# A change to a kernel

A Trainium2 kernel in Tile for eight cores. Each change is traced through the code before it is run; then its result is given, and at the end why.

## The inputs

From the reference program:

~~~python
kernel_name = 'mk_seq_postln_d1_jaxref_r8_d7400a'
~~~

The reference program's inputs, by name, type and shape, before any split over the cores:

~~~text
L0_attn_x: bfloat16 [4, 512, 128]
L0_attn_qkv_w: bfloat16 [384, 128]
L0_attn_qkv_b: bfloat16 [384]
L0_attn_fc_w: bfloat16 [128, 128]
L0_attn_fc_b: bfloat16 [128]
L0_ffn_w1_w: bfloat16 [512, 128]
L0_ffn_w1_s: bfloat16 [512]
L0_ffn_w2_w: bfloat16 [512, 128]
L0_ffn_w2_s: bfloat16 [512]
L0_ffn_h1_w: bfloat16 [512, 512]
L0_ffn_h1_s: bfloat16 [512]
L0_ffn_h2_w: bfloat16 [512, 512]
L0_ffn_h2_s: bfloat16 [512]
L0_ffn_w3_w: bfloat16 [128, 512]
L0_ffn_w3_s: bfloat16 [128]
~~~

## The kernel

This version passes the check below.

~~~python
import contextlib
import math
import concourse.bass as bass
import concourse.tile as tile
from concourse import mybir
from concourse.libnrt import ArmIdentity
from concourse.kernels.custom_comms.operand import get_peer_info
AF = mybir.ActivationFunctionType
OP = mybir.AluOpType
AX = mybir.AxisListType
ENG = mybir.EngineType
F32 = mybir.dt.float32
BF = mybir.dt.bfloat16
SCALE = 8 ** -0.5
EPS = 1e-5
SHIFT = 70.0 / SCALE
ARMS = 128
GROW = 1.0234375
L_MIN = 1e-34
def input_shard_spec():
    batch = ("core_a", "core_b")
    spec = {"L0_attn_x": (batch, None, None)}
    for n in ("w1", "w2"):
        spec[f"L0_ffn_{n}_w"] = (batch, None)
        spec[f"L0_ffn_{n}_s"] = (batch,)
    for n in ("h1", "h2"):
        spec[f"L0_ffn_{n}_w"] = (batch, "hbm")
        spec[f"L0_ffn_{n}_s"] = (batch,)
    return spec
def _rank_addr(arm, r):
    want = arm.logical - arm.logical % 8 + r
    for k in range(ARMS):
        a = ArmIdentity(k, n=ARMS)
        if a.logical == want and a.pa.rid == arm.pa.rid:
            return a.pa
    raise ValueError(want)
def kernel(tc, ins, outs):
    nc = tc.nc
    out = outs[0]
    with tc.sbuf_pool(name="cst", bufs=1) as cst, tc.sbuf_pool(name="wrk", bufs=2) as wrk, \
            tc.sbuf_pool(name="pp", bufs=1) as pp, \
            tc.psum_pool(name="ps", bufs=2) as ps:
        order = {ENG.PE, ENG.Activation, ENG.DVE, ENG.Pool, ENG.SP}
        k = _Kernel(tc, nc, ins, cst, wrk, ps, pp)
        with contextlib.ExitStack() as spool:
            k.pss = spool.enter_context(tc.psum_pool(name="pss", bufs=2))
            with tc.manual_schedule(engines=order):
                k.start()
                k.front()
            with tc.manual_schedule(engines={ENG.Activation}):
                k.attend()
                spool.close()
                k.clear()
                with tc.collective(replica_groups=[list(range(8))], shared_outs=[k.every[:]], sems=1) as cc, \
                        tc.psum_pool(name="pst", bufs=4, reuse_waits="tile") as k.pst:
                    k.cc = cc
                    k.tail()
        o2 = out[:, :, :].rearrange("b (r p t) e -> p (b r) t e", r=2, p=128)
        nc.sync.dma_start(out=o2[:, 0], in_=k.mine[:])
        nc.sync.dma_start(out=o2[:, 1:8], in_=k.every[:, 1:8])
class _Kernel:
    def __init__(self, tc, nc, ins, cst, wrk, ps, pp):
        self.tc, self.nc, self.ins, self.cst, self.wrk, self.ps, self.pp = tc, nc, ins, cst, wrk, ps, pp
    def c(self, shape, name, dt=BF):
        return self.cst.tile(shape, dt, name=name)
    def ld(self, eng, shape, name, src):
        t = self.c(shape, name)
        eng.dma_start(out=t[:], in_=src)
        return t
    def start(self):
        nc, ins, g, v = self.nc, self.ins, self.nc.gpsimd, self.nc.vector
        self.hb = nc.tensor.partition_id() % 2
        x = ins["L0_attn_x"]
        self.xk = self.ld(nc.sync, [128, 2, 2, 128], "xk", x[0, :, :].rearrange("(h p t) d -> p h t d", h=2, p=128))
        self.wn = self.ld(nc.scalar, [96, 4, 128], "wn", ins["L0_attn_qkv_w"][:, :].rearrange("(c p) d -> p c d", p=96))
        nc.scalar.preload_act_table_set("natural_log_exp_and_others")
        col = lambda n: ins[n].rearrange("(p o) -> p o", p=128)
        self.brow0 = self.ld(nc.sync, [1, 384], "brow0", ins["L0_attn_qkv_b"].rearrange("(o e) -> o e", o=1))
        self.raw = self.c([128, 768], "raw")
        self.sraw = self.c([128, 4], "sraw")
        o = 0
        for i, n in enumerate(("w1", "w2", "h1", "h2")):
            w = ins[f"L0_ffn_{n}_w"]
            nc.sync.dma_start(out=self.raw[:, o:o + w.shape[1]], in_=w[:, :])
            o += w.shape[1]
        for i, n in enumerate(("w1", "w2", "h1", "h2")):
            nc.sync.dma_start(out=self.sraw[:, i:i + 1], in_=col(f"L0_ffn_{n}_s"))
        self.s3 = self.ld(nc.sync, [128, 1], "s3", col("L0_ffn_w3_s"))
        self.n3 = self.ld(nc.sync, [128, 512], "n3", ins["L0_ffn_w3_w"][:, :])
        self.vb = self.c([128, 1], "vb")
        nc.sync.dma_start(out=self.vb[:], in_=ins["L0_attn_qkv_b"].rearrange("(h s j) -> h j s", s=3, j=8)[:, :, 2])
        self.fcw = self.ld(nc.sync, [128, 128], "fcw", ins["L0_attn_fc_w"][:, :])
        self.fcb = self.ld(nc.sync, [128, 1], "fcb", col("L0_attn_fc_b"))
        self.zz = self.c([128, 512], "zz")
        v.memset(self.zz[:], 0.0)
        self.wTp = self.c([128, 2, 8, 32], "wTp")
        v.memset(self.wTp[:], 0.0)
        self.bpad = self.c([1, 8, 32], "bpad")
        v.memset(self.bpad[:], 0.0)
        v.memset(self.bpad[:, :, 16:18], -SHIFT)
        self.one1 = self.c([1, 128], "one1")
        v.memset(self.one1[:], 1.0)
        self.every = self.c([128, 8, 2, 128], "every")
        self.mine = self.c([128, 2, 128], "mine")
        self.x1T = self.c([128, 256], "x1T")
        self.r2 = [self.c([128, 2, 256], f"r2{i}") for i in range(2)]
        self.pt3 = [self.c([128, 1024], f"p{i}") for i in range(3)]
        self.ident = ident = self.c([128, 128], "ident")
        g.memset(ident[:], 0.0)
        hm = self.hm = self.c([128, 4, 2], "hm", F32)
        g.memset(hm[:], 1.0)
        spr = self.c([128, 4, 2], "spr", F32)
        g.memset(spr[:], 0.0)
        self.selN = self.c([128, 4, 32], "selN")
        g.memset(self.selN[:], 0.0)
        g.affine_select(out=ident[:], in_=ident[:], compare_op=OP.not_equal, fill=1.0, base=0,
                        pattern=[[-1, 128]], channel_multiplier=1)
        g.affine_select(out=hm[:], in_=hm[:], compare_op=OP.is_ge, fill=0.0, base=0,
                        pattern=[[-32, 4], [-8, 2]], channel_multiplier=1)
        g.affine_select(out=hm[:], in_=hm[:], compare_op=OP.is_ge, fill=0.0, base=7,
                        pattern=[[32, 4], [8, 2]], channel_multiplier=-1)
        g.affine_select(out=spr[:], in_=spr[:], compare_op=OP.not_equal, fill=1.0, base=-16,
                        pattern=[[-32, 4], [-1, 2]], channel_multiplier=1)
        g.tensor_scalar(self.selN[:, :, 16:18], hm[:], GROW, None, op0=OP.mult)
        self.tiny = self.c([128, 1], "tiny", F32)
        g.memset(self.tiny[:], 1e-30)
        self.eps = self.c([128, 1], "eps", F32)
        g.memset(self.eps[:], EPS)
        self.onesc = self.c([128, 1], "onesc")
        g.memset(self.onesc[:], 1.0)
        self.lm = self.c([128, 3], "lm", F32)
        self.lrow = self.c([1, 16, 9], "lrow")
        g.memset(self.lrow[:], 0.0)
        g.memset(self.lrow[:, :, 8:9], 1e-37)
        self.nhalf = self.c([128, 1], "nhalf", F32)
        g.memset(self.nhalf[:], -0.5)
        self.vaug = self.c([128, 4, 16, 9], "vaug")
        g.memset(self.vaug[:, :, :, 8:9], 1.0)
        hs = self.c([128, 8], "hs")
        g.tensor_tensor(hs[:], hm[:].rearrange("p g j -> p (g j)"), spr[:].rearrange("p g j -> p (g j)"), op=OP.add)
        self.mk = self.c([128, 8, 128], "mk")
        g.tensor_copy(self.mk[:], hs[:].unsqueeze(2).to_broadcast([128, 8, 128]))
        self.kneg = self.c([128, 1], "kneg", F32)
        v.tensor_reduce(out=self.kneg[:], in_=spr[:].rearrange("p g j -> p (g j)"), axis=AX.X, op=OP.add, negate=True)
    def dummy(self, k, n=256):
        for _ in range(k):
            self.nc.tensor.matmul(self.dm[:, 0:n], lhsT=self.zz[:, 0:128], rhs=self.zz[:, 0:n], start=True, stop=True)
    def front(self):
        nc, ps, wrk, v, a, pe = self.nc, self.ps, self.wrk, self.nc.vector, self.nc.scalar, self.nc.tensor
        ident, wTp, vaug = self.ident, self.wTp, self.vaug
        self.dmk = None
        self.sp, self.pt, self.o, self.ab, self.on, self.y, self.oT, self.x1 = {}, {}, {}, {}, {}, {}, {}, {}
        self.dm = ps.tile([128, 512], F32, name="dm", tag="o")
        pe.matmul(self.dm[:, 0:256], lhsT=self.zz[:, 0:128], rhs=self.zz[:, bass.ds(self.hb * 256, 256)], start=True, stop=True)
        self.dummy(3)
        xp = ps.tile([128, 512], BF, name="xp", tag="m")
        for i in range(4):
            pe.transpose(xp[:, i * 128:(i + 1) * 128], self.xk[:, i // 2, i % 2, :], ident[:])
        self.xT = xT = self.c([128, 576], "xT")
        v.memset(xT[:, 512:576], 0.0)
        v.tensor_copy(xT[:, 0:512], xp[:])
        a.copy(self.bpad[:, :, 0:16].rearrange("o h (a j) -> o h a j", a=2),
               self.brow0[:].rearrange("o (h a s j) -> o s h a j", a=2, s=3, j=8)[:, 0])
        wp = [ps.tile([128, 192], BF, name="wp0", tag="m"), self.pss.tile([128, 192], BF, name="wp1", tag="s")]
        for i in range(4):
            pe.transpose(wp[i // 2][:, 96 * (i % 2):96 * (i % 2) + 96], self.wn[:, i, :], ident[0:96, 0:96])
        qp0 = ps.tile([128, 258], F32, name="qp0", tag="o")
        for i in range(2):
            pe.matmul(qp0[:, 256 + i:257 + i], lhsT=self.bpad[:, 4 * i:4 * i + 4].rearrange("o g r -> o (g r)"),
                      rhs=self.one1[:, 0:1], start=True, stop=True)
        wpv = [w[:].rearrange("d (h a s j) -> d s h a j", a=2, s=3, j=8) for w in wp]
        wto = lambda q, i: wTp[:, q, 4 * i:4 * i + 4, 0:16].rearrange("d h (a j) -> d h a j", a=2)
        v.tensor_copy(wto(1, 0), wpv[0][:, 1])
        a.copy(wto(0, 0), wpv[0][:, 0])
        v.tensor_copy(wto(1, 1), wpv[1][:, 1])
        v.tensor_copy(wto(0, 1), wpv[1][:, 0])
        bcol = self.bcol = self.c([128, 2], "bcol", F32)
        v.tensor_copy(bcol[:], qp0[:, 256:258])
        wTv = self.c([128, 128], "wTv")
        for i in range(2):
            a.copy(wTv[:, 64 * i:64 * i + 64].rearrange("d (h j) -> d h j", j=8),
                   wp[i][:].rearrange("d (h s j) -> d s h j", s=3, j=8)[:, 2])
        kT = self.kT = [self.c([128, 512], f"kT{i}") for i in range(2)]
        qm = self.qm = [[self.c([128, 2, 4, 128], f"qm{i}{t}") for t in range(2)] for i in range(2)]
        selN = self.selN[:].rearrange("p g r -> p (g r)")
        def projk(i, dst):
            pe.matmul(dst, lhsT=wTp[:, 1, 4 * i:4 * i + 4].rearrange("d g r -> d (g r)"), rhs=xT[:, 0:512], start=True, stop=True)
        def projq(i, dst):
            pe.matmul(dst, lhsT=wTp[:, 0, 4 * i:4 * i + 4].rearrange("d g r -> d (g r)"),
                      rhs=xT[:, bass.ds(self.hb * 256, 256)], start=True, stop=True)
        def qfin(i, t, src, ct):
            xq = wrk.tile([128, 128], BF, name=f"xq{i}{t}", tag="xq")
            if i == 0:
                v.scalar_tensor_tensor(out=xq[:], in0=src, scalar=bcol[:, 0:1], in1=ct, op0=OP.add, op1=OP.add)
            else:
                v.tensor_tensor(xq[:], src, ct, op=OP.add)
            for hq in range(2):
                v.tensor_tensor(qm[i][t][:, hq], xq[:].unsqueeze(1).to_broadcast([128, 4, 128]),
                                self.mk[:, 4 * hq:4 * hq + 4], op=OP.mult)
        qsq = [self.c([128, 256], f"qsq{i}") for i in range(2)]
        ksq = [self.c([128, 512], f"ksq{i}") for i in range(2)]
        k2 = [self.c([128, 1], f"k2{i}", F32) for i in range(2)]
        kp = self.pss.tile([128, 2, 512], F32, name="kp", tag="s")
        projk(0, kp[:, 0])
        projq(0, qp0[:, 0:256])
        vp = self.pss.tile([128, 2, 512], F32, name="vp", tag="s")
        projk(1, vp[:, 1])
        kn = ps.tile([128, 512], F32, name="kn0", tag="m")
        for w in (slice(0, 256), slice(256, 512)):
            a.activation(ksq[0][:, w], kp[:, 0, w], AF.Square)
            pe.matmul(kn[:, w], lhsT=selN, rhs=ksq[0][:, w], start=True, stop=True)
        a.activation(qsq[0][:], qp0[:, 0:256], AF.Square, bias=bcol[:, 0:1])
        a.activation(kT[0][:], kp[:, 0], AF.Identity, bias=self.kneg[:])
        qn0 = ps.tile([128, 256], F32, name="qn0", tag="m")
        pe.matmul(qn0[:], lhsT=selN, rhs=qsq[0][:], start=True, stop=True)
        v.tensor_reduce(out=k2[0][:], in_=kn[:], axis=AX.X, op=OP.max)
        v.tensor_scalar(kT[1][:], vp[:, 1], self.kneg[:], None, op0=OP.add)
        qp1 = ps.tile([128, 256], F32, name="qp1", tag="m")
        projq(1, qp1[:])
        self.dummy(2)
        for kt in range(4):
            pe.matmul(vp[:, 0, kt * 128:(kt + 1) * 128], lhsT=xT[:, kt * 128:(kt + 1) * 128], rhs=wTv[:], start=True, stop=True)
        lq = [self.c([128, 128], f"lq{t}", F32) for t in range(2)]
        ct = [self.c([128, 128], f"ct{t}") for t in range(2)]
        for t in range(2):
            a.activation(lq[t][:], qn0[:, 128 * t:128 * t + 128], AF.Ln, bias=self.tiny[:], scale=k2[0][:])
            a.activation(ct[t][:], lq[t][:], AF.Exp, scale=0.5)
        a.copy(vaug[:, :, :, 0:8], vp[:, 0].rearrange("p (k h j) -> p k h j", k=4, j=8))
        a.activation(ksq[1][:], kT[1][:], AF.Square)
        self.consts2()
        self.dummy(2)
        self.wprep()
        qfin(0, 0, qp0[:, 0:128], ct[0][:])
        self.S(0)
        self.S(1)
        self.oinit(0)
        self.wevac()
        qs1 = self.c([128, 256], "qs1", F32)
        v.tensor_scalar(qs1[:], qp1[:], bcol[:, 1:2], None, op0=OP.add)
        v.tensor_tensor(qsq[1][:], qs1[:], qs1[:], op=OP.mult)
        kn1 = ps.tile([128, 512], F32, name="kn1", tag="m")
        pe.matmul(kn1[:], lhsT=selN, rhs=ksq[1][:], start=True, stop=True)
        qn1 = ps.tile([128, 256], F32, name="qn1", tag="m")
        pe.matmul(qn1[:], lhsT=selN, rhs=qsq[1][:], start=True, stop=True)
        v.tensor_reduce(out=k2[1][:], in_=kn1[:], axis=AX.X, op=OP.max)
        qk1 = self.c([128, 256], "qk1", F32)
        v.tensor_scalar(qk1[:], qn1[:], k2[1][:], 1e-30, op0=OP.mult, op1=OP.add)
        qfin(0, 1, qp0[:, 128:256], ct[1][:])
        self.share()
        self.attend = lambda: self._attend(locals_)
        locals_ = dict(qfin=qfin, qk1=qk1, qs1=qs1)
    def _attend(self, d):
        ps, v, a, pe = self.ps, self.nc.vector, self.nc.scalar, self.nc.tensor
        qfin, qk1, qs1 = (d[n] for n in "qfin qk1 qs1".split())
        ct1 = self.c([128, 256], "ct1")
        def guard_s1():
            a.activation(qk1[:], qk1[:], AF.Ln)
            a.activation(ct1[:], qk1[:], AF.Exp, scale=0.5)
        def qfin1(t):
            return lambda: qfin(1, t, qs1[:, 128 * t:128 * t + 128], ct1[:, 128 * t:128 * t + 128])
        acts = {2: guard_s1}
        fill = {
            2: [qfin1(0)], 3: [self.fcprep], 4: [qfin1(1)], 5: [self.bprep], 6: [self.w3prep],
            8: [lambda: self.ypre(0)], 9: [lambda: self.norm(0), lambda: self.low(0)],
            10: [lambda: self.onT(0)], 11: [lambda: self.fc(0), lambda: self.ln1(0), lambda: self.norm(1), lambda: self.low(1)],
            12: [lambda: self.onT(1)], 13: [lambda: self.ypre(1), lambda: self.fc(1), lambda: self.ln1(1)],
            14: [lambda: self.x1t(0), lambda: self.keep(1)],
        }
        with self.tc.manual_schedule(engines={ENG.PE, ENG.Activation}):
            for n in range(16):
                self.EX(n)
                if n in acts:
                    acts[n]()
                if n + 2 < 16:
                    self.S(n + 2)
                self.AV(n)
                for f in fill.get(n, []):
                    f()
    def tail(self):
        a = self.nc.scalar
        a.preload_act_table_set("gelu_and_others")
        self.norm(2)
        self.x1t(1)
        self.ypre(2)
        self.onT(2)
        self.fc(2)
        self.low(2)
        self.l12(0)
        self.flag()
        def late():
            with self.tc.high_priority():
                self.ln1(2)
                self.x1t(2)
        g0 = self.glu(0, late)
        p0 = self.hl(0, "h1", g0)
        self.l12(1)
        g1 = self.glu(1)
        r0 = self.gelu(0, "h1", p0)
        p1 = self.hl(1, "h1", g1)
        p0 = self.hl(0, "h2", r0)
        r1 = self.gelu(1, "h1", p1)
        self.gelu(0, "h2", p0)
        p1 = self.hl(1, "h2", r1)
        f0 = self.fin(0)
        self.gelu(1, "h2", p1)
        self.ln2(0, f0)
        self.count()
        f1 = self.fin(1)
        self.ln2(1, f1)
        self.redo()
        self.send()
    def clear(self):
        e = self.every[:].rearrange("p r t d -> p (r t d)")
        self.nc.gpsimd.tensor_scalar(e[:, 0:512], self.allw[:, 7, 0:512], 0.0, None, op0=OP.mult)
        for w in range(1, 4):
            self.nc.gpsimd.tensor_copy(e[:, 512 * w:512 * w + 512], e[:, 0:512])
    def flag(self):
        nc, wrk, ps = self.nc, self.wrk, self.ps
        cp = ps.tile([1, 1], F32, name="cp", tag="m")
        ok = wrk.tile([128, 3], BF, name="ok", tag="ok")
        nc.vector.tensor_scalar(ok[:], self.lm[:], L_MIN, None, op0=OP.is_ge)
        for t in range(3):
            nc.tensor.matmul(cp[:], lhsT=self.onesc[:], rhs=ok[:, t:t + 1], start=(t == 0), stop=(t == 2))
        self.cnt = wrk.tile([1, 1], mybir.dt.int32, name="cnt", tag="cnt")
        nc.vector.tensor_copy(self.cnt[:], cp[:])
    def count(self):
        engines = [ENG.PE, ENG.Activation, ENG.DVE, ENG.Pool]
        self.good = self.nc.values_load(self.cnt[0:1, 0:1], engines=engines, min_val=0, max_val=384)
    def redo(self):
        tc, nc, wrk = self.tc, self.nc, self.wrk
        mine2 = self.c([128, 2, 128], "mine2")
        with tc.If(self.good < 384):
            for t in range(3):
                self.exact(t)
                self.norm(t, paired=False)
                self.ypre(t)
                self.onT(t, paired=False)
                self.fc(t)
                self.lnx(t, self.y[t], "a")
                self.diag(t, self.rx)
                nc.vector.tensor_copy(self.x1[t][:], self.y[t][:, 0:128])
                self.x1t(t)
            for t in range(2):
                self.l12(t)
                r = self.gelu(t, "h1", self.hl(t, "h1", self.glu(t)))
                self.gelu(t, "h2", self.hl(t, "h2", r))
            for t in range(2):
                f = self.fin(t)
                self.lnx(t, f, "b")
                nc.vector.tensor_scalar(mine2[:, t], f[:, 0:128], self.rx[:], None, op0=OP.mult)
            nc.gpsimd.tensor_copy(self.mine[:], mine2[:])
    def lnx(self, t, y, nm):
        nc, wrk = self.nc, self.wrk
        j2 = wrk.tile([128, 129], BF, name=f"xj{nm}{t}", tag="j2")
        self.rx = wrk.tile([128, 1], F32, name=f"rx{nm}{t}", tag="rs")
        nc.scalar.activation(j2[:], y[:], AF.Square, scale=128 ** -0.5, accum_out=self.rx[:])
        nc.scalar.activation(self.rx[:], self.rx[:], AF.Ln)
        nc.scalar.activation(self.rx[:], self.rx[:], AF.Exp, scale=-0.5)
    def exact(self, t):
        nc, wrk, pe, v = self.nc, self.wrk, self.nc.tensor, self.nc.vector
        o = self.o[t] = self.ps.tile([128, 512], F32, name=f"xo{t}", tag="o")
        ov = o[:, 0:144].rearrange("p (h j) -> p h j", j=9)
        for st in range(2):
            qp = self.ps.tile([128, 128], F32, name=f"xqp{t}{st}", tag="m")
            pe.matmul(qp[:], lhsT=self.wTp[:, 0, 4 * st:4 * st + 4].rearrange("d g r -> d (g r)"),
                      rhs=self.xT[:, bass.ds(self.hb * 256 + self.off[t], 128)], start=True, stop=True)
            qs = wrk.tile([128, 128], BF, name=f"xqs{t}{st}", tag="xqs")
            v.tensor_scalar(qs[:], qp[:], self.bcol[:, st:st + 1], SCALE, op0=OP.add, op1=OP.mult)
            qh = wrk.tile([128, 8, 128], BF, name=f"xqh{t}{st}", tag="xqh")
            v.tensor_tensor(qh[:], qs[:].unsqueeze(1).to_broadcast([128, 8, 128]),
                            self.hm[:].rearrange("p g j -> p (g j)").unsqueeze(2).to_broadcast([128, 8, 128]), op=OP.mult)
            for i in range(0, 8, 2):
                nm = wrk.tile([128, 2], F32, name=f"xm{t}{st}{i}", tag="xm")
                p = wrk.tile([128, 2, 512], BF, name=f"xp{t}{st}{i}", tag="xp")
                tp = self.pst.tile([128, 2, 4, 128], BF, name=f"xt{t}{st}{i}", tag="t")
                pT = wrk.tile([128, 2, 4, 128], BF, name=f"xpT{t}{st}{i}", tag="xpT")
                for j in range(2):
                    s = self.pst.tile([128, 512], F32, name=f"xs{t}{st}{i}{j}", tag="t")
                    pe.matmul(s[:], lhsT=qh[:, i + j], rhs=self.kT[st][:], start=True, stop=True)
                    v.tensor_reduce(out=nm[:, j:j + 1], in_=s[:], axis=AX.X, op=OP.max, negate=True)
                    nc.scalar.activation(p[:, j], s[:], AF.Exp, bias=nm[:, j:j + 1])
                    for k in range(4):
                        pe.transpose(tp[:, j, k], p[:, j, 128 * k:128 * k + 128], self.ident[:])
                v.tensor_copy(pT[:], tp[:])
                for j in range(2):
                    h = 8 * st + i + j
                    for k in range(4):
                        pe.matmul(ov[:, h], lhsT=pT[:, j, k], rhs=self.vaug[:, k, h], start=(k == 0 and h == 0),
                                  stop=(k == 3), skip_group_check=True)
    def consts2(self):
        g, s = self.nc.gpsimd, self
        s.cen = s.c([128, 128], "cen")
        g.tensor_scalar(s.cen[:], s.ident[:], 1.0 / 128, None, op0=OP.subtract)
        s.cen2 = s.c([128, 128], "cen2")
        g.tensor_scalar(s.cen2[:], s.cen[:], 2.0, None, op0=OP.mult)
        s.wt = {}
        f = s.c([128, 4], "sf", F32)
        g.tensor_copy(f[:], s.sraw[:])
        s.ws = s.c([128, 768], "ws")
        for i, (lo, hi) in enumerate(((0, 128), (128, 256), (256, 512), (512, 768))):
            g.tensor_scalar(s.ws[:, lo:hi], s.raw[:, lo:hi], f[:, i:i + 1], 0.5 if i == 1 else 1.0, op0=OP.mult, op1=OP.mult)
        f3 = s.c([128, 1], "sf3", F32)
        g.tensor_copy(f3[:], s.s3[:])
        s.w3s = s.c([128, 512], "ws3")
        g.tensor_scalar(s.w3s[:], s.n3[:], f3[:], None, op0=OP.mult)
        s.dup = s.c([128, 64], "dup")
        g.tensor_tensor(s.dup[:], s.ident[:, 0:64], s.ident[:, 64:128], op=OP.add)
        s.onz = [s.c([128, 16, 8], f"onz{i}") for i in range(2)]
        s.oTz = [s.c([128, 128], f"oTz{i}") for i in range(2)]
        for z in s.onz + s.oTz:
            g.memset(z[:], 0.0)
    def wprep(self):
        nc = self.nc
        p = self.ps.tile([128, 5, 128], BF, name="pw", tag="m")
        nc.tensor.transpose(p[:, 0], self.ws[:, bass.ds(self.hb * 128, 128)], self.ident[:])
        for i in range(4):
            nc.tensor.transpose(p[:, 1 + i], self.ws[:, 256 + 128 * i:384 + 128 * i], self.ident[:])
        self.myw = self.c([128, 640], "myw")
        self.pw = p
    def wevac(self):
        self.nc.vector.tensor_copy(self.myw[:], self.pw[:].rearrange("p i f -> p (i f)"))
    def share(self):
        tc = self.tc
        self.allw = self.c([128, 8, 640], "allw")
        with tc.collective(replica_groups=[list(range(8))], shared_outs=[self.allw[:]], sems=1) as cc:
            cc.remote_dma_broadcast_einops(self.allw[:], self.myw[:], remote_sem=cc.sems[0], repeat="R p f -> S p R f")
            cc.wait_inc(cc.sems[0], 16, acquire=[self.allw[:]])
    def w12(self, i, c):
        return self.allw[:, 2 * c + i, 0:128]
    def wh(self, name, k, c):
        o = (128 if name == "h1" else 384) + 128 * (k % 2)
        return self.allw[:, 2 * c + k // 2, o:o + 128]
    off = (0, 128, 192)
    col = (slice(0, 128), slice(128, 192), slice(192, 256))
    batch = (slice(0, 192), slice(192, 256))
    chunks = [(0, 0, h, k) for h in (0, 1) for k in (0, 1)] + [(1, 0, 0, 0), (1, 0, 0, 1)] + \
        [(0, 1, h, k) for h in (0, 1) for k in (0, 1)] + [(t, st, 0, k) for t, st in ((1, 1), (2, 0), (2, 1)) for k in (0, 1)]
    def S(self, n):
        t, st, hq, kp = self.chunks[n]
        sp = self.sp[n] = self.pss.tile([128, 1024], F32, name=f"s{n}", tag="s")
        qm = self.qm[st]
        for kk in range(2):
            k0 = (2 * kp + kk) * 128
            dst = sp[:, 512 * kk:512 * kk + 512]
            if t == 0:
                rhs = qm[0][:, hq]
                dst = dst.rearrange("p (h q) -> p h q", h=4)
            else:
                o = self.off[t] - 128
                rhs = qm[1][:].rearrange("p a g q -> p (a g) q")[:, :, o:o + 64]
                dst = dst.rearrange("p (h q) -> p h q", h=8)
            self.nc.tensor.matmul(dst, lhsT=self.kT[st][:, k0:k0 + 128], rhs=rhs, start=True, stop=True)
    def EX(self, n):
        self.pt[n] = self.pt3[n % 3]
        self.nc.scalar.activation(self.pt[n][:], self.sp[n][:], AF.Exp, scale=SCALE)
    def oinit(self, t):
        self.o[t] = self.ps.tile([128, 512], F32, name=f"o{t}", tag="o")
        self.nc.tensor.matmul(self.o[t][:, 0:144], lhsT=self.one1[:, 0:128], rhs=self.lrow[:].rearrange("o h j -> o (h j)"),
                              start=True, stop=False, skip_group_check=True)
    def keep(self, k):
        if self.dmk is None:
            self.dmk = self.ps.tile([128, 512], F32, name="dmk", tag="o")
        for _ in range(k):
            self.nc.tensor.matmul(self.dmk[:], lhsT=self.zz[:, 0:128], rhs=self.zz[:], start=True, stop=True)
    def AV(self, n):
        t, st, hq, kp = self.chunks[n]
        if t not in self.o:
            self.oinit(t)
        ov = self.o[t][:, 0:144].rearrange("p (h j) -> p h j", j=9)
        step = 2 if t else 1
        for kk in range(2):
            for i in range(4):
                h = 8 * st + 4 * hq + step * i
                kt = 2 * kp + kk
                q0 = 512 * kk + 128 * i
                self.nc.tensor.matmul(ov[:, h:h + step], lhsT=self.pt[n][:, q0:q0 + 128], rhs=self.vaug[:, kt, h:h + step],
                                      start=False, stop=(kt == 3), skip_group_check=True)
    def fcprep(self):
        nc, ps = self.nc, self.ps
        fp = ps.tile([128, 128], F32, name="fp", tag="m")
        nc.tensor.matmul(fp[:], lhsT=self.fcw[:], rhs=self.cen[:], start=True, stop=True)
        fcT = self.wt["fc"] = self.c([128, 128], "fcT")
        nc.vector.tensor_copy(fcT[:], fp[:])
    def bprep(self):
        nc, ps = self.nc, self.ps
        bp = ps.tile([1, 128], F32, name="bp", tag="m")
        nc.tensor.matmul(bp[:], lhsT=self.vb[:], rhs=self.wt["fc"][:], start=True, stop=False)
        nc.tensor.matmul(bp[:], lhsT=self.fcb[:], rhs=self.cen[:], start=False, stop=True)
        self.brow = self.c([1, 128], "brow")
        nc.vector.tensor_copy(self.brow[:], bp[:])
    def w3prep(self):
        nc = self.nc
        p = self.ps.tile([128, 4, 128], F32, name="p3", tag="m")
        w3 = self.w3s
        for k in range(4):
            nc.tensor.matmul(p[:, k], lhsT=w3[:, 128 * k:128 * k + 128], rhs=self.cen[:], start=True, stop=True)
        w = self.wt["3"] = self.c([128, 4, 128], "T3")
        nc.vector.tensor_copy(w[:], p[:])
    def norm(self, t, paired=True):
        nc, wrk = self.nc, self.wrk
        ov = self.o[t][:, 0:144].rearrange("p (h j) -> p h j", j=9)
        rc = wrk.tile([128, 16, 1], F32, name=f"rc{t}", tag="rc")
        nc.vector.reciprocal(rc[:], ov[:, :, 8:9])
        if t and paired:
            on = self.on[t] = self.onz[t - 1]
            for i in range(2):
                r = slice(64 * i, 64 * i + 64)
                nc.vector.tensor_tensor(on[r, i::2], ov[r, i::2, 0:8], rc[r, i::2].to_broadcast([64, 8, 8]), op=OP.mult)
        else:
            on = self.on[t] = wrk.tile([128, 16, 8], BF, name=f"on{t}", tag="on")
            nc.vector.tensor_tensor(on[:], ov[:, :, 0:8], rc[:].to_broadcast([128, 16, 8]), op=OP.mult)
    def low(self, t):
        ov = self.o[t][:, 0:144].rearrange("p (h j) -> p h j", j=9)
        self.nc.vector.tensor_reduce(out=self.lm[:, t:t + 1], in_=ov[:, :, 8], axis=AX.X, op=OP.min)
    def ypre(self, t):
        nc, ps = self.nc, self.ps
        y = self.y[t] = ps.tile([128, 129], F32, name=f"y{t}", tag="m")
        nc.vector.memset(y[:, 128:129], (128 * EPS) ** 0.5)
        nc.tensor.matmul(y[:, 0:128], lhsT=self.xT[:, bass.ds(self.hb * 256 + self.off[t], 128)], rhs=self.cen2[:],
                         start=True, stop=False)
        nc.tensor.matmul(y[:, 0:128], lhsT=self.one1[:, 0:128], rhs=self.brow[:], start=False, stop=False)
    def onT(self, t, paired=True):
        nc, wrk, ps = self.nc, self.wrk, self.ps
        on = self.on[t][:].rearrange("p h j -> p (h j)")
        if t and paired:
            tp = ps.tile([128, 64], F32, name=f"tp{t}", tag="m")
            nc.tensor.matmul(tp[:], lhsT=on, rhs=self.dup[:], start=True, stop=True)
            self.oT[t] = self.oTz[t - 1]
            nc.vector.tensor_copy(self.oT[t][:, 0:64], tp[:])
        else:
            tp = ps.tile([128, 128], BF, name=f"tp{t}", tag="m")
            nc.tensor.transpose(tp[:], on, self.ident[:])
            self.oT[t] = wrk.tile([128, 128], BF, name=f"oT{t}", tag="oT")
            nc.vector.tensor_copy(self.oT[t][:], tp[:])
    def fc(self, t):
        self.nc.tensor.matmul(self.y[t][:, 0:128], lhsT=self.oT[t][:], rhs=self.wt["fc"][:], start=False, stop=True)
    def rstd(self, t, y, nm):
        nc, wrk = self.nc, self.wrk
        j2 = wrk.tile([128, 129], BF, name=f"j{nm}{t}", tag="j2")
        ss = wrk.tile([128, 1], F32, name=f"ss{nm}{t}", tag="ss")
        nc.scalar.activation(j2[:], y[:], AF.Square, scale=128 ** -0.5, accum_out=ss[:])
        rs = wrk.tile([128, 1], F32, name=f"rs{nm}{t}", tag="rs")
        nc.gpsimd.tensor_tensor(rs[:], ss[:], self.nhalf[:], op=OP.pow)
        ys = wrk.tile([128, 128], BF, name=f"ys{nm}{t}", tag="ys")
        nc.scalar.copy(ys[:], y[:, 0:128])
        return rs, ys
    def diag(self, t, rs):
        self.x1[t] = self.wrk.tile([128, 128], BF, name=f"ys{t}", tag="ys")
        self.dg = self.wrk.tile([128, 128], BF, name=f"dg{t}", tag="dg")
        self.nc.vector.tensor_scalar(self.dg[:], self.ident[:], rs[:], None, op0=OP.mult)
    def ln1(self, t):
        nc, wrk = self.nc, self.wrk
        if t < 2:
            st = wrk.tile([128, 6], F32, name=f"st{t}", tag="st")
            nc.vector.bn_stats(st[:], self.y[t][:, 0:128])
            mv = wrk.tile([128, 2], F32, name=f"mv{t}", tag="mv")
            nc.vector.bn_aggr(mv[:], st[:])
            rs = wrk.tile([128, 1], F32, name=f"rs{t}", tag="rs")
            nc.gpsimd.tensor_scalar(mv[:, 1:2], mv[:, 1:2], EPS, None, op0=OP.add)
            nc.gpsimd.tensor_tensor(rs[:], mv[:, 1:2], self.nhalf[:], op=OP.pow)
            ys = wrk.tile([128, 128], BF, name=f"ys{t}", tag="ys")
            nc.vector.tensor_copy(ys[:], self.y[t][:, 0:128])
        else:
            rs, ys = self.rstd(t, self.y[t], "a")
        self.diag(t, rs)
        self.x1[t] = ys
    def x1t(self, t):
        nc, ps, w = self.nc, self.ps, 64 if t else 128
        tp = ps.tile([128, 128], F32, name=f"xtp{t}", tag="m")
        nc.tensor.matmul(tp[:, 0:w], lhsT=self.x1[t][:], rhs=self.dg[:, 0:w], start=True, stop=True)
        nc.vector.tensor_copy(self.x1T[:, self.col[t]], tp[:, 0:w])
    def l12(self, t):
        w = self.batch[t].stop - self.batch[t].start
        a = [self.pst.tile([128, 2, w], F32, name=f"a{t}{hf}", tag="t") for hf in range(2)]
        if t == 0:
            b = [self.pst.tile([128, 2, w], F32, name=f"b{t}{hf}", tag="t") for hf in range(2)]
            b = [x[:] for x in b]
        else:
            b = self.ps.tile([128, 4, w], F32, name=f"b{t}", tag="m")
            b = [b[:, 0:2], b[:, 2:4]]
        for i, dst, hf in ((0, a[0], 0), (0, a[1], 1), (1, b[0], 0), (1, b[1], 1)):
            for c in range(2):
                self.nc.tensor.matmul(dst[:, c], lhsT=self.w12(i, 2 * hf + c), rhs=self.x1T[:, self.batch[t]], start=True, stop=True)
        self.ab[t] = a, b, w
    def glu(self, t, hook=None):
        nc, wrk = self.nc, self.wrk
        a, b, w = self.ab[t]
        new = lambda n, hf, dt: wrk.tile([128, 2, w], dt, name=f"{n}{t}{hf}", tag=f"{n}{hf}{t}")
        th = [new("th", hf, F32) for hf in range(2)]
        u, bs, gt = ([new(n, hf, BF) for hf in range(2)] for n in ("u", "bs", "g"))
        def tanh(hf):
            nc.scalar.activation(th[hf][:], a[hf][:], AF.Tanh, scale=0.5)
        def side(hf):
            nc.scalar.copy(bs[hf][:], b[hf])
        def prod1(hf):
            nc.vector.scalar_tensor_tensor(out=u[hf][:], in0=th[hf][:], scalar=1.0, in1=a[hf][:], op0=OP.add, op1=OP.mult)
        def prod2(hf):
            nc.vector.tensor_tensor(gt[hf][:], u[hf][:], bs[hf][:], op=OP.mult)
        tanh(0), tanh(1), side(0)
        if hook:
            hook()
        side(1)
        prod1(0), prod1(1), prod2(0), prod2(1)
        return gt
    def hl(self, t, name, src):
        w = self.batch[t].stop - self.batch[t].start
        ps = [self.pst.tile([128, 2, w], F32, name=f"h{name}{t}{hf}", tag="t") for hf in range(2)]
        for ks, hf in (((0, 1), 0), ((0, 1), 1), ((2, 3), 0), ((2, 3), 1)):
            for k in ks:
                for c in range(2):
                    self.nc.tensor.matmul(ps[hf][:, c], lhsT=self.wh(name, k, 2 * hf + c),
                                          rhs=src[k // 2][:, k % 2], start=(k == 0 and c == 0),
                                          stop=(k == 3), skip_group_check=True)
        return ps
    def gelu(self, t, name, p):
        w = self.batch[t].stop - self.batch[t].start
        rs = []
        for hf in range(2):
            if name == "h1":
                r = self.wrk.tile([128, 2, w], BF, name=f"r{name}{t}{hf}", tag=f"r{name}{hf}{t}")
                rs.append(r)
                dst = r[:]
            else:
                dst = self.r2[hf][:, :, self.batch[t]]
            self.nc.scalar.activation(dst, p[hf][:], AF.Gelu)
        return rs
    def fin(self, t):
        nc = self.nc
        tok = slice(128 * t, 128 * t + 128)
        f = self.ps.tile([128, 129], F32, name=f"f{t}", tag="o")
        nc.vector.memset(f[:, 128:129], (128 * EPS) ** 0.5)
        nc.tensor.matmul(f[:, 0:128], lhsT=self.x1T[:, tok], rhs=self.cen[:], start=True, stop=False)
        for k in range(4):
            nc.tensor.matmul(f[:, 0:128], lhsT=self.r2[k // 2][:, k % 2, tok], rhs=self.wt["3"][:, k], start=False, stop=(k == 3))
        return f
    def ln2(self, t, f):
        nc, wrk = self.nc, self.wrk
        rs, fs = self.rstd(t, f, "b")
        nc.vector.tensor_scalar(self.mine[:, t], fs[:], rs[:], None, op0=OP.mult)
    def send(self):
        tc, cc, every, mine = self.tc, self.cc, self.every, self.mine
        for arm in tc.SwitchCoreId([ENG.Pool], n=ARMS):
            r = arm.logical % 8
            if r != 0:
                pi = get_peer_info(arm.pa, _rank_addr(arm, 0))
                cc.remote_dma(every[:, r], mine[:], remote_sem=cc.sems[0], pid=pi.peer_pid,
                              routing_id=pi.peer_routing_id, dma_engine_mask=pi.peer_dma_mask)
            else:
                tot = sum(bin(get_peer_info(_rank_addr(arm, k), arm.pa).peer_dma_mask).count("1") for k in range(1, 8))
                cc.wait_entry_barrier(synchronizes=[every[:]])
                cc.wait_inc(cc.sems[0], tot, acquire=[every[:]])
~~~

## The check

Each version is built for the chip and then run in the instruction-level simulator with its race detector on. The run must end, and the outputs must be finite and agree with the reference within bounds. A version can fail by a data race, a semaphore race, a deadlock, NaN or inf, wrong values, a read of memory that it has not written, or a refusal by the build. The simulator fills memory that was never written with NaN and refuses most reads of bytes that still belong to an earlier tile. Tile gives a tile its slot at its first write; tiles of one tag take their slots in the order in which the code first writes them, while other ready work may be reordered; a deadlock over slots is found when the kernel is built.

## Change 1, to the kernel above

~~~diff
--- before.py
+++ after.py
@@ -87,10 +87,13 @@
             nc.sync.dma_start(out=self.sraw[:, i:i + 1], in_=col(f"L0_ffn_{n}_s"))
         self.s3 = self.ld(nc.sync, [128, 1], "s3", col("L0_ffn_w3_s"))
         self.n3 = self.ld(nc.sync, [128, 512], "n3", ins["L0_ffn_w3_w"][:, :])
-        self.vb = self.c([128, 1], "vb")
-        nc.sync.dma_start(out=self.vb[:], in_=ins["L0_attn_qkv_b"].rearrange("(h s j) -> h j s", s=3, j=8)[:, :, 2])
+        self.vb = self.c([128, 128], "vb")
+        self.fcb = self.c([128, 128], "fcb")
+        for z in (self.vb, self.fcb):
+            v.memset(z[:], 0.0)
+        nc.sync.dma_start(out=self.vb[:, 0:1], in_=ins["L0_attn_qkv_b"].rearrange("(h s j) -> h j s", s=3, j=8)[:, :, 2])
         self.fcw = self.ld(nc.sync, [128, 128], "fcw", ins["L0_attn_fc_w"][:, :])
-        self.fcb = self.ld(nc.sync, [128, 1], "fcb", col("L0_attn_fc_b"))
+        nc.sync.dma_start(out=self.fcb[:, 0:1], in_=col("L0_attn_fc_b"))
         self.zz = self.c([128, 512], "zz")
         v.memset(self.zz[:], 0.0)
         self.wTp = self.c([128, 2, 8, 32], "wTp")
@@ -129,9 +132,12 @@
         self.onesc = self.c([128, 1], "onesc")
         g.memset(self.onesc[:], 1.0)
         self.lm = self.c([128, 3], "lm", F32)
-        self.lrow = self.c([1, 16, 9], "lrow")
+        self.lrow = self.c([128, 16, 9], "lrow")
         g.memset(self.lrow[:], 0.0)
-        g.memset(self.lrow[:, :, 8:9], 1e-37)
+        g.memset(self.lrow[0:1, :, 8:9], 1e-37)
+        self.row01 = self.c([128, 128], "row01")
+        g.memset(self.row01[:], 0.0)
+        g.memset(self.row01[0:2], 1.0)
         self.nhalf = self.c([128, 1], "nhalf", F32)
         g.memset(self.nhalf[:], -0.5)
         self.vaug = self.c([128, 4, 16, 9], "vaug")
@@ -149,7 +155,7 @@
         nc, ps, wrk, v, a, pe = self.nc, self.ps, self.wrk, self.nc.vector, self.nc.scalar, self.nc.tensor
         ident, wTp, vaug = self.ident, self.wTp, self.vaug
         self.dmk = None
-        self.sp, self.pt, self.o, self.ab, self.on, self.y, self.oT, self.x1 = {}, {}, {}, {}, {}, {}, {}, {}
+        self.sp, self.pt, self.o, self.ab, self.on, self.y, self.oT, self.x1, self.dg = {}, {}, {}, {}, {}, {}, {}, {}, {}
         self.dm = ps.tile([128, 512], F32, name="dm", tag="o")
         pe.matmul(self.dm[:, 0:256], lhsT=self.zz[:, 0:128], rhs=self.zz[:, bass.ds(self.hb * 256, 256)], start=True, stop=True)
         self.dummy(3)
@@ -259,14 +265,21 @@
         def qfin1(t):
             return lambda: qfin(1, t, qs1[:, 128 * t:128 * t + 128], ct1[:, 128 * t:128 * t + 128])
         acts = {2: guard_s1}
+        def bias():
+            self.bprep()
+            qfin1(0)()
+            self.bevac()
+        def ys():
+            self.yalloc()
+            self.ypre()
         fill = {
-            2: [qfin1(0)], 3: [self.fcprep], 4: [qfin1(1)], 5: [self.bprep], 6: [self.w3prep],
-            8: [lambda: self.ypre(0)], 9: [lambda: self.norm(0), lambda: self.low(0)],
-            10: [lambda: self.onT(0)], 11: [lambda: self.fc(0), lambda: self.ln1(0), lambda: self.norm(1), lambda: self.low(1)],
-            12: [lambda: self.onT(1)], 13: [lambda: self.ypre(1), lambda: self.fc(1), lambda: self.ln1(1)],
-            14: [lambda: self.x1t(0), lambda: self.keep(1)],
+            1: [self.fcprep], 2: [bias], 3: [self.w3prep], 4: [qfin1(1)], 6: [ys],
+            9: [lambda: self.norm(0), lambda: self.low(0)],
+            10: [lambda: self.onT(0)], 11: [lambda: self.fc(0), lambda: self.norm(1), lambda: self.stats(0), lambda: self.low(1)],
+            12: [lambda: self.onT(1), lambda: self.diag(0, self.rs)], 13: [lambda: self.fc(1), lambda: self.ln1(1)],
+            14: [lambda: self.x1t(0), lambda: self.keep(1), lambda: self.x1t(1)],
         }
-        with self.tc.manual_schedule(engines={ENG.PE, ENG.Activation}):
+        with self.tc.manual_schedule(engines={ENG.PE, ENG.Activation, ENG.DVE, ENG.Pool}):
             for n in range(16):
                 self.EX(n)
                 if n in acts:
@@ -280,8 +293,6 @@
         a = self.nc.scalar
         a.preload_act_table_set("gelu_and_others")
         self.norm(2)
-        self.x1t(1)
-        self.ypre(2)
         self.onT(2)
         self.fc(2)
         self.low(2)
@@ -316,13 +327,13 @@
             self.nc.gpsimd.tensor_copy(e[:, 512 * w:512 * w + 512], e[:, 0:512])
     def flag(self):
         nc, wrk, ps = self.nc, self.wrk, self.ps
-        cp = ps.tile([1, 1], F32, name="cp", tag="m")
+        cp = self.cp
         ok = wrk.tile([128, 3], BF, name="ok", tag="ok")
         nc.vector.tensor_scalar(ok[:], self.lm[:], L_MIN, None, op0=OP.is_ge)
         for t in range(3):
-            nc.tensor.matmul(cp[:], lhsT=self.onesc[:], rhs=ok[:, t:t + 1], start=(t == 0), stop=(t == 2))
+            nc.tensor.matmul(cp, lhsT=self.onesc[:], rhs=ok[:, t:t + 1], start=(t == 0), stop=(t == 2))
         self.cnt = wrk.tile([1, 1], mybir.dt.int32, name="cnt", tag="cnt")
-        nc.vector.tensor_copy(self.cnt[:], cp[:])
+        nc.vector.tensor_copy(self.cnt[:], cp)
     def count(self):
         engines = [ENG.PE, ENG.Activation, ENG.DVE, ENG.Pool]
         self.good = self.nc.values_load(self.cnt[0:1, 0:1], engines=engines, min_val=0, max_val=384)
@@ -333,12 +344,16 @@
             for t in range(3):
                 self.exact(t)
                 self.norm(t, paired=False)
-                self.ypre(t)
+            self.yalloc()
+            self.ypre()
+            for t in range(3):
                 self.onT(t, paired=False)
                 self.fc(t)
                 self.lnx(t, self.y[t], "a")
                 self.diag(t, self.rx)
-                nc.vector.tensor_copy(self.x1[t][:], self.y[t][:, 0:128])
+                x1 = wrk.tile([128, 128], BF, name=f"xx1{t}", tag="ys")
+                nc.vector.tensor_copy(x1[:], self.y[t][:, 0:128])
+                self.x1[t] = x1[:]
                 self.x1t(t)
             for t in range(2):
                 self.l12(t)
@@ -353,7 +368,7 @@
         nc, wrk = self.nc, self.wrk
         j2 = wrk.tile([128, 129], BF, name=f"xj{nm}{t}", tag="j2")
         self.rx = wrk.tile([128, 1], F32, name=f"rx{nm}{t}", tag="rs")
-        nc.scalar.activation(j2[:], y[:], AF.Square, scale=128 ** -0.5, accum_out=self.rx[:])
+        nc.scalar.activation(j2[:], y[:, 0:129], AF.Square, scale=128 ** -0.5, accum_out=self.rx[:])
         nc.scalar.activation(self.rx[:], self.rx[:], AF.Ln)
         nc.scalar.activation(self.rx[:], self.rx[:], AF.Exp, scale=-0.5)
     def exact(self, t):
@@ -387,12 +402,17 @@
                     for k in range(4):
                         pe.matmul(ov[:, h], lhsT=pT[:, j, k], rhs=self.vaug[:, k, h], start=(k == 0 and h == 0),
                                   stop=(k == 3), skip_group_check=True)
+    @staticmethod
+    def bf(val):
+        m, e = math.frexp(val)
+        return math.ldexp(round(m * 256) / 256, e)
     def consts2(self):
         g, s = self.nc.gpsimd, self
         s.cen = s.c([128, 128], "cen")
         g.tensor_scalar(s.cen[:], s.ident[:], 1.0 / 128, None, op0=OP.subtract)
-        s.cen2 = s.c([128, 128], "cen2")
-        g.tensor_scalar(s.cen2[:], s.cen[:], 2.0, None, op0=OP.mult)
+        s.cen2 = s.c([128, 130], "cen2")
+        g.memset(s.cen2[:, 128:130], 0.0)
+        g.tensor_scalar(s.cen2[:, 0:128], s.cen[:], 2.0, None, op0=OP.mult)
         s.wt = {}
         f = s.c([128, 4], "sf", F32)
         g.tensor_copy(f[:], s.sraw[:])
@@ -403,6 +423,16 @@
         g.tensor_copy(f3[:], s.s3[:])
         s.w3s = s.c([128, 512], "ws3")
         g.tensor_scalar(s.w3s[:], s.n3[:], f3[:], None, op0=OP.mult)
+        s.brow = s.c([128, 130], "brow")
+        g.memset(s.brow[:, 128:130], 0.0)
+        for c, val in ((128, (128 * EPS) ** 0.5), (129, 128 * EPS * 32)):
+            hi = s.bf(val)
+            g.memset(s.brow[0:2, c:c + 1], val - hi)
+            g.memset(s.brow[0:1, c:c + 1], hi)
+        s.ys = [s.c([128, 130], f"ys{t}") for t in range(2)]
+        for y in s.ys:
+            g.memset(y[:, 128:129], 0.0)
+            g.memset(y[:, 129:130], 1 / 32)
         s.dup = s.c([128, 64], "dup")
         g.tensor_tensor(s.dup[:], s.ident[:, 0:64], s.ident[:, 64:128], op=OP.add)
         s.onz = [s.c([128, 16, 8], f"onz{i}") for i in range(2)]
@@ -455,7 +485,7 @@
         self.nc.scalar.activation(self.pt[n][:], self.sp[n][:], AF.Exp, scale=SCALE)
     def oinit(self, t):
         self.o[t] = self.ps.tile([128, 512], F32, name=f"o{t}", tag="o")
-        self.nc.tensor.matmul(self.o[t][:, 0:144], lhsT=self.one1[:, 0:128], rhs=self.lrow[:].rearrange("o h j -> o (h j)"),
+        self.nc.tensor.matmul(self.o[t][:, 0:144], lhsT=self.row01[:], rhs=self.lrow[:].rearrange("o h j -> o (h j)"),
                               start=True, stop=False, skip_group_check=True)
     def keep(self, k):
         if self.dmk is None:
@@ -483,11 +513,12 @@
         nc.vector.tensor_copy(fcT[:], fp[:])
     def bprep(self):
         nc, ps = self.nc, self.ps
-        bp = ps.tile([1, 128], F32, name="bp", tag="m")
+        bp = ps.tile([128, 128], F32, name="bp", tag="m")
         nc.tensor.matmul(bp[:], lhsT=self.vb[:], rhs=self.wt["fc"][:], start=True, stop=False)
         nc.tensor.matmul(bp[:], lhsT=self.fcb[:], rhs=self.cen[:], start=False, stop=True)
-        self.brow = self.c([1, 128], "brow")
-        nc.vector.tensor_copy(self.brow[:], bp[:])
+        self.bp = bp
+    def bevac(self):
+        self.nc.vector.tensor_copy(self.brow[:, 0:128], self.bp[:])
     def w3prep(self):
         nc = self.nc
         p = self.ps.tile([128, 4, 128], F32, name="p3", tag="m")
@@ -507,68 +538,70 @@
                 r = slice(64 * i, 64 * i + 64)
                 nc.vector.tensor_tensor(on[r, i::2], ov[r, i::2, 0:8], rc[r, i::2].to_broadcast([64, 8, 8]), op=OP.mult)
         else:
-            on = self.on[t] = wrk.tile([128, 16, 8], BF, name=f"on{t}", tag="on")
+            on = self.on[t] = wrk.tile([128, 16, 8], BF, name=f"on{t}", tag=f"on{t}")
             nc.vector.tensor_tensor(on[:], ov[:, :, 0:8], rc[:].to_broadcast([128, 16, 8]), op=OP.mult)
     def low(self, t):
         ov = self.o[t][:, 0:144].rearrange("p (h j) -> p h j", j=9)
         self.nc.vector.tensor_reduce(out=self.lm[:, t:t + 1], in_=ov[:, :, 8], axis=AX.X, op=OP.min)
-    def ypre(self, t):
-        nc, ps = self.nc, self.ps
-        y = self.y[t] = ps.tile([128, 129], F32, name=f"y{t}", tag="m")
-        nc.vector.memset(y[:, 128:129], (128 * EPS) ** 0.5)
-        nc.tensor.matmul(y[:, 0:128], lhsT=self.xT[:, bass.ds(self.hb * 256 + self.off[t], 128)], rhs=self.cen2[:],
-                         start=True, stop=False)
-        nc.tensor.matmul(y[:, 0:128], lhsT=self.one1[:, 0:128], rhs=self.brow[:], start=False, stop=False)
+    def yalloc(self):
+        yb = self.yb = self.ps.tile([128, 512], F32, name="y", tag="m")
+        self.y = {t: yb[:, 130 * t:130 * t + 130] for t in range(3)}
+        sc = self.ps.tile([128, 512], F32, name="scr", tag="m")
+        self.cp = sc[0:1, 0:1]
+        self.tp = {0: sc[:, 0:128], 1: sc[:, 256:320], 2: sc[:, 384:448]}
+        self.xtp = {0: sc[:, 128:256], 1: sc[:, 320:384], 2: sc[:, 448:512]}
+    def ypre(self):
+        mm = self.nc.tensor.matmul
+        yb = self.yb[:, 0:390].rearrange("p (t e) -> p t e", t=3)
+        mm(yb, lhsT=self.row01[:], rhs=self.brow[:].unsqueeze(1).to_broadcast([128, 3, 130]), start=True, stop=False,
+           skip_group_check=True)
+        for t in range(3):
+            mm(self.y[t], lhsT=self.xT[:, bass.ds(self.hb * 256 + self.off[t], 128)], rhs=self.cen2[:],
+               start=False, stop=False, skip_group_check=True)
     def onT(self, t, paired=True):
-        nc, wrk, ps = self.nc, self.wrk, self.ps
+        nc, wrk, tp = self.nc, self.wrk, self.tp[t]
         on = self.on[t][:].rearrange("p h j -> p (h j)")
-        if t and paired:
-            tp = ps.tile([128, 64], F32, name=f"tp{t}", tag="m")
-            nc.tensor.matmul(tp[:], lhsT=on, rhs=self.dup[:], start=True, stop=True)
-            self.oT[t] = self.oTz[t - 1]
-            nc.vector.tensor_copy(self.oT[t][:, 0:64], tp[:])
-        else:
-            tp = ps.tile([128, 128], BF, name=f"tp{t}", tag="m")
-            nc.tensor.transpose(tp[:], on, self.ident[:])
-            self.oT[t] = wrk.tile([128, 128], BF, name=f"oT{t}", tag="oT")
-            nc.vector.tensor_copy(self.oT[t][:], tp[:])
+        oT = self.oT[t] = self.oTz[t - 1] if t else wrk.tile([128, 128], BF, name=f"oT{t}", tag="oT")
+        w = 64 if t else 128
+        nc.tensor.matmul(tp, lhsT=on, rhs=self.dup[:] if t and paired else self.ident[:, 0:w], start=True, stop=True)
+        nc.vector.tensor_copy(oT[:, 0:w], tp)
     def fc(self, t):
-        self.nc.tensor.matmul(self.y[t][:, 0:128], lhsT=self.oT[t][:], rhs=self.wt["fc"][:], start=False, stop=True)
+        self.nc.tensor.matmul(self.y[t][:, 0:128], lhsT=self.oT[t][:], rhs=self.wt["fc"][:], start=False, stop=True, skip_group_check=True)
     def rstd(self, t, y, nm):
         nc, wrk = self.nc, self.wrk
         j2 = wrk.tile([128, 129], BF, name=f"j{nm}{t}", tag="j2")
         ss = wrk.tile([128, 1], F32, name=f"ss{nm}{t}", tag="ss")
-        nc.scalar.activation(j2[:], y[:], AF.Square, scale=128 ** -0.5, accum_out=ss[:])
-        rs = wrk.tile([128, 1], F32, name=f"rs{nm}{t}", tag="rs")
-        nc.gpsimd.tensor_tensor(rs[:], ss[:], self.nhalf[:], op=OP.pow)
+        nc.scalar.activation(j2[:], y[:, 0:129], AF.Square, scale=128 ** -0.5, accum_out=ss[:])
+        rs = self.pow(t, ss, nm)
         ys = wrk.tile([128, 128], BF, name=f"ys{nm}{t}", tag="ys")
         nc.scalar.copy(ys[:], y[:, 0:128])
-        return rs, ys
+        return rs, ys[:]
+    def pow(self, t, ss, nm):
+        rs = self.wrk.tile([128, 1], F32, name=f"rs{nm}{t}", tag="rs")
+        self.nc.gpsimd.tensor_tensor(rs[:], ss[:], self.nhalf[:], op=OP.pow)
+        return rs
     def diag(self, t, rs):
-        self.x1[t] = self.wrk.tile([128, 128], BF, name=f"ys{t}", tag="ys")
-        self.dg = self.wrk.tile([128, 128], BF, name=f"dg{t}", tag="dg")
-        self.nc.vector.tensor_scalar(self.dg[:], self.ident[:], rs[:], None, op0=OP.mult)
-    def ln1(self, t):
+        dg = self.dg[t] = self.wrk.tile([128, 128], BF, name=f"dg{t}", tag="dg")
+        self.nc.vector.tensor_scalar(dg[:], self.ident[:], rs[:], None, op0=OP.mult)
+    def stats(self, t):
         nc, wrk = self.nc, self.wrk
         if t < 2:
-            st = wrk.tile([128, 6], F32, name=f"st{t}", tag="st")
-            nc.vector.bn_stats(st[:], self.y[t][:, 0:128])
-            mv = wrk.tile([128, 2], F32, name=f"mv{t}", tag="mv")
-            nc.vector.bn_aggr(mv[:], st[:])
-            rs = wrk.tile([128, 1], F32, name=f"rs{t}", tag="rs")
-            nc.gpsimd.tensor_scalar(mv[:, 1:2], mv[:, 1:2], EPS, None, op0=OP.add)
-            nc.gpsimd.tensor_tensor(rs[:], mv[:, 1:2], self.nhalf[:], op=OP.pow)
-            ys = wrk.tile([128, 128], BF, name=f"ys{t}", tag="ys")
-            nc.vector.tensor_copy(ys[:], self.y[t][:, 0:128])
+            ys = self.ys[t]
+            nc.vector.tensor_copy(ys[:, 0:128], self.y[t][:, 0:128])
+            ss = wrk.tile([128, 1], F32, name=f"ss{t}", tag="ss")
+            j = wrk.tile([128, 130], BF, name=f"j{t}", tag="j")
+            nc.vector.scalar_tensor_tensor(out=j[:], in0=self.y[t], scalar=1 / 128, in1=ys[:], op0=OP.mult, op1=OP.mult,
+                                           accum_out=ss[:])
+            self.x1[t], self.rs = ys[:, 0:128], self.pow(t, ss, "a")
         else:
-            rs, ys = self.rstd(t, self.y[t], "a")
-        self.diag(t, rs)
-        self.x1[t] = ys
+            self.rs, self.x1[t] = self.rstd(t, self.y[t], "a")
+    def ln1(self, t):
+        self.stats(t)
+        self.diag(t, self.rs)
     def x1t(self, t):
-        nc, ps, w = self.nc, self.ps, 64 if t else 128
-        tp = ps.tile([128, 128], F32, name=f"xtp{t}", tag="m")
-        nc.tensor.matmul(tp[:, 0:w], lhsT=self.x1[t][:], rhs=self.dg[:, 0:w], start=True, stop=True)
-        nc.vector.tensor_copy(self.x1T[:, self.col[t]], tp[:, 0:w])
+        nc, tp, w = self.nc, self.xtp[t], 64 if t else 128
+        nc.tensor.matmul(tp, lhsT=self.x1[t], rhs=self.dg[t][:, 0:w], start=True, stop=True)
+        nc.vector.tensor_copy(self.x1T[:, self.col[t]], tp)
     def l12(self, t):
         w = self.batch[t].stop - self.batch[t].start
         a = [self.pst.tile([128, 2, w], F32, name=f"a{t}{hf}", tag="t") for hf in range(2)]
~~~

### Trace

1. Hunks in order.
   - `start`: `vb` and `fcb` become [128,128], zeroed, with a DMA into column 0. `lrow` becomes [128,16,9]. `row01` is new.
   - `front`: a dict `self.dg`.
   - `_attend`: new fill table; DVE and Pool join the manual schedule.
   - `tail`: `x1t(1)` and `ypre(2)` go. `flag`: `cp` becomes a slice.
   - `redo`: one `yalloc` and `ypre` for all t; `x1` comes from tag "ys".
   - `consts2`: `cen2` [128,130], `brow` [128,130], two persistent `ys`.
   - `oinit`, `bprep`/`bevac`: 128-row operands.
   - `yalloc`: two full PSUM banks of tag "m", `y` and `scr`.
   - `ypre`, `onT`, `fc`, `rstd`, `stats`, `ln1`, `x1t`: slices of those banks.

2. Bias operands. `v.memset(z[:], 0.0)` covers both tiles, then each DMA writes `[:, 0:1]`. The overlap gives DVE then DMA an ordered edge. The DMA source and the 128 single elements of the destination keep their counts (16x8 and 128). In `bp`, lhsT columns 1..127 are zero, so row 0 is the bias and rows 1..127 are 0. `bevac` copies all 128 rows into `brow[:, 0:128]`.

3. `row01` has rows 0 and 1 at 1.0. In `oinit` the sum over K is lrow row 0 plus row 1, that is 1e-37 plus 0 in the ninth column and 0 elsewhere: the same seed as before. For `brow` column 128, `memset(brow[0:2])` writes val - hi, then `[0:1]` writes hi, so rows 0 and 1 sum to val. `bf` rounds the mantissa to 8 bits, so hi is exact in BF. Rows 2..127 of columns 128:130 were set to 0 first. All 128 rows are written before use.

4. Statistics. y column 129 is 128·EPS·32, and ys column 129 is 1/32. The product times 1/128 is EPS. Column 128 is multiplied by ys = 0. The sum of y·bf(y)/128 is the variance only if the mean is zero: cen, cen2 and the centred fcT and bias row make it so. The t = 2 path squares columns 0:129, where column 128 gives (128·EPS)/128 = EPS, and column 129 is left out. Does the fused DVE op take two PSUM tensors? No: in0 is PSUM and in1 is `ys` in SBUF, and `accum_out` is F32. The Trainium skill's PSUM page permits at most one PSUM tensor input on VectorE, and this stays inside it.

5. Accumulation in the y bank. Columns are 130t..130t+129, so 390 of 512. The first matmul with `start=True` writes all 390, with a [128,3,130] output and a broadcast moving operand of equal shape. Could a later start clear another group? The three cen2 matmuls and all three `fc` use `start=False`; each adds. The PSUM page says first_mm clears the bank's bits, and only one such matmul hits this bank. cen2 columns 128:130 are memset to 0, so the constants survive.

6. The scr bank. tp0 0:128, xtp0 128:256, tp1 256:320, xtp1 320:384, tp2 384:448, xtp2 448:512. Every one is a single start/stop matmul whose data stays even when a later start clears bits. `cp` at [0:1,0:1] is a three-matmul group. tp0 was copied at n = 10, before it. Could x1t(2) come between the cp matmuls? It is traced later in the same tile and on the same engine, where Tile keeps queue order within a bank. Engine pairs on either bank, such as `stats(0)` on DVE beside `fc(1)` on PE, are serialized by bank within the tensor.

7. Tag "m", two slots, by first write: kn1, qn1, fp (n=1), bp (n=2), p3 (n=3), y (n=6), scr (n=10, first onT). fp needs kn1's reduce, bp needs qn1's read; both are earlier on DVE. y takes bp's slot after `bevac` at n = 2, scr takes p3's after its copy at n = 3. Next is b1 in `l12(1)`: it follows the `late` hook in trace, where `ln1(2)` reads y last and `x1t(2)` reads scr last. No cycle.

8. Tag "o": o0, o1 (AV(4)), o2 (AV(12)), dmk (n=14). o2 needs norm(0) and low(0) from n = 9; dmk needs norm(1) and low(1) from n = 11. Neither waits on a later instruction.

9. In-order walk with four manual engines.
   - n=2: ACT guard_s1; PE S(4), AV(2), bp; DVE qfin1(0), then bevac. S(6) at n=4 reads qm[1][0], already written. S(10) at n=8 reads qm[1][1] from n=4.
   - n=11: PE AV(11), fc(0); DVE norm(1) waits AV(11), stats(0) waits fc(0), low(1); Pool pow.
   - n=12: PE AV(12), then onT(1) waits norm(1); DVE copies, diag(0) waits pow. `self.rs` is still rs0, since stats(1) runs at 13.
   - n=13: fc(1), stats(1), diag(1).
   - n=14: x1t(0), keep, x1t(1) with dg0 and dg1 in two slots. dg2 in the tail reuses dg0's slot after x1t(0).
   Every wait points backwards.

10. Types. `y[t]` and `tp` are access patterns, and uses changed from `tp[:]` to `tp`. `x1[t]` is set from `ys[:, 0:128]`, `ys[:]` or `x1[:]`, and `lhsT=self.x1[t]` matches. `ln2` uses `fs[:]` on a pattern, a plain slice. `f` is 129 wide, which `y[:, 0:129]` fits.

11. The `redo` branch. The three `on{t}` tags hold on0..on2 across the loop. Identity columns 0:64 give tokens 128..191 for t=1 and 192..255 for t=2, in `oTz` whose columns 64:128 remain zero. The xT slice ends at 256+192+128 = 576, its width. `qp` tiles of tag "m" end before y and scr start, and b1 follows `x1t(2)`.

12. Weighing. Nothing found fails on any schedule. The riskiest new access is the three-way y accumulation in one bank, closed by the sole `start=True` in `ypre` covering all 390 columns. Some risk is left in the `accum_out` form of `scalar_tensor_tensor`, whose reduction the printed lines do not state. The forecast is a pass.

Verdict before the run: it passes the check (chance of passing: 80 in 100).

### Result

The version passed the check.

## Why change 1 passed

A near version deadlocked:

~~~text
concourse.bass_interp.DeadlockException: Deadlock detected!
Tile xqp10_1116 (needed by I-1117, InstMatmult from kernel.py::380) is waiting for a slot of tag 'm' of pool 'ps' (bufs=2); all of that tag's slots are held by scr_848, y_847.
If the tiles on a line above must be live at the same time, raise bufs= for their tag or give some of them another tag.
Core 0, ins I-1119, InstTensorScalarPtr from kernel.py::383 deadlocked waiting for instruction I-1117, InstMatmult from kernel.py::380 to complete in instruction I-1119
Core 0, ins I-1121, InstTensorTensor from kernel.py::385 deadlocked waiting for instruction I-1119, InstTensorScalarPtr from kernel.py::383 to complete in instruction I-1121
[cut]
~~~

From that version to this one (the hunks that bear on the fault; one other is left out):

~~~diff
--- before.py
+++ after.py
@@ -272,6 +272,5 @@
         def ys():
             self.yalloc()
-            for t in range(3):
-                self.ypre(t)
+            self.ypre()
         fill = {
             1: [self.fcprep], 2: [bias], 3: [self.w3prep], 4: [qfin1(1)], 6: [ys],
@@ -343,9 +342,10 @@
         mine2 = self.c([128, 2, 128], "mine2")
         with tc.If(self.good < 384):
-            self.yalloc()
             for t in range(3):
                 self.exact(t)
                 self.norm(t, paired=False)
-                self.ypre(t)
+            self.yalloc()
+            self.ypre()
+            for t in range(3):
                 self.onT(t, paired=False)
                 self.fc(t)
@@ -539,5 +539,5 @@
                 nc.vector.tensor_tensor(on[r, i::2], ov[r, i::2, 0:8], rc[r, i::2].to_broadcast([64, 8, 8]), op=OP.mult)
         else:
-            on = self.on[t] = wrk.tile([128, 16, 8], BF, name=f"on{t}", tag="on")
+            on = self.on[t] = wrk.tile([128, 16, 8], BF, name=f"on{t}", tag=f"on{t}")
             nc.vector.tensor_tensor(on[:], ov[:, :, 0:8], rc[:].to_broadcast([128, 16, 8]), op=OP.mult)
     def low(self, t):
@@ -545,15 +545,18 @@
         self.nc.vector.tensor_reduce(out=self.lm[:, t:t + 1], in_=ov[:, :, 8], axis=AX.X, op=OP.min)
     def yalloc(self):
-        yb = self.ps.tile([128, 512], F32, name="y", tag="m")
+        yb = self.yb = self.ps.tile([128, 512], F32, name="y", tag="m")
         self.y = {t: yb[:, 130 * t:130 * t + 130] for t in range(3)}
-        self.cp = yb[0:1, 400:401]
         sc = self.ps.tile([128, 512], F32, name="scr", tag="m")
+        self.cp = sc[0:1, 0:1]
         self.tp = {0: sc[:, 0:128], 1: sc[:, 256:320], 2: sc[:, 384:448]}
         self.xtp = {0: sc[:, 128:256], 1: sc[:, 320:384], 2: sc[:, 448:512]}
-    def ypre(self, t):
-        nc, y = self.nc, self.y[t]
-        nc.tensor.matmul(y, lhsT=self.xT[:, bass.ds(self.hb * 256 + self.off[t], 128)], rhs=self.cen2[:],
-                         start=True, stop=False)
-        nc.tensor.matmul(y, lhsT=self.row01[:], rhs=self.brow[:], start=False, stop=False)
+    def ypre(self):
+        mm = self.nc.tensor.matmul
+        yb = self.yb[:, 0:390].rearrange("p (t e) -> p t e", t=3)
+        mm(yb, lhsT=self.row01[:], rhs=self.brow[:].unsqueeze(1).to_broadcast([128, 3, 130]), start=True, stop=False,
+           skip_group_check=True)
+        for t in range(3):
+            mm(self.y[t], lhsT=self.xT[:, bass.ds(self.hb * 256 + self.off[t], 128)], rhs=self.cen2[:],
+               start=False, stop=False, skip_group_check=True)
     def onT(self, t, paired=True):
         nc, wrk, tp = self.nc, self.wrk, self.tp[t]
~~~

The place where this could most easily break is the `redo` branch. `yalloc` makes `y` and `scr` in pool `ps`, tag "m", `bufs=2`, so once both are written that tag has no free slot. `exact(t)` also needs a slot there for each `xqp` tile.

The near version looped exact, norm, ypre, onT. In trip 0 `ypre(0)` wrote `y` and `onT(0)` wrote `scr`, and later trips still use both. In trip 1 `xqp10_1116` found the tag "held by scr_848, y_847". The message thus names the tiles and the slot rule.

Here all three `exact(t)` and `norm(t, paired=False)` calls come first, then `self.yalloc()`, `self.ypre()`, then the second loop. In the code's order three normalised tiles are now written before the first is read, and `tag=f"on{t}"` gives each its own. With one tag "on" at `bufs=2`, on2 would wait for on0, which only the later `onT(0)` reads (not run).

The near version also put `start=True` in each `ypre(t)` on one bank. By the Trainium skill's PSUM page, a first_mm clears the whole bank's written bits, so the later `fc(0)` and `fc(1)` would overwrite their partial sums (masked by the deadlock, not run). Here one `start=True` covers all 390 columns.

On a chip. No chip run of this version is shown, and a pass in the simulator leaves that open.

The trace in hindsight. Step 11 decided the real danger: "`qp` tiles of tag "m" end before y and scr start", with three `on{t}` tags. Step 5 closed the second fault, the repeated `start=True`.

Step 3 is false in "rows 0 and 1 sum to val": `brow` is bf16, so the residue `val - hi` is itself rounded, and the sum is val only to that rounding.

The result settles step 12's doubt for the simulator: the `accum_out` of `scalar_tensor_tensor` gives values within the bounds. Step 6's order of `cp` against `x1t(2)` rests on queue order and on the DVE copy of `cp` traced between them, in `tail`, where PE is not under the manual schedule.

To carry over. When small PSUM tiles of a two-slot tag are merged into two long-lived banks, recount every other tile of that tag in each branch, the rarely taken fallback included, and check that only one `start=True` opens the groups that stay open together in the same bank and 32-partition quadrant.
